# A change to a kernel

A Trainium2 kernel in Tile for eight cores. Each change is traced through the code before it is run; then its result is given, and at the end why.

## The inputs

From the reference program:

~~~python
kernel_name = 'mk_prb_d1_jaxref_r4_85c1eb'
~~~

The reference program's inputs, by name, type and shape, before any split over the cores:

~~~text
L0_attn_x: bfloat16 [4, 512, 512]
L0_attn_w_in: bfloat16 [512, 2320]
L0_attn_conv_w: bfloat16 [1280, 4]
L0_attn_conv_b: bfloat16 [1280]
L0_attn_dt_bias: bfloat16 [16]
L0_attn_A_log: bfloat16 [16]
L0_attn_D: bfloat16 [16]
L0_attn_norm_w: bfloat16 [1024]
L0_attn_w_out: bfloat16 [1024, 512]
L0_ffn_W1: bfloat16 [2048, 512]
L0_ffn_W2: bfloat16 [512, 2048]
L0_ffn_W3: bfloat16 [2048, 512]
~~~

## The kernel

This version passes the check below.

~~~python
import numpy as np
import ml_dtypes
import concourse.bass as bass
from concourse import mybir
from concourse.replica_groups import PhysicalAddress, get_dma_mask_from_physical, logical_to_physical_core_id
ACT = mybir.ActivationFunctionType
ALU = mybir.AluOpType
BF = mybir.dt.bfloat16
F32 = mybir.dt.float32
GROUPS = [list(range(8))]
ALL = ("core_a", "core_b", "hbm")
def input_shard_spec():
    return {
        "L0_attn_x": (("core_a", "core_b"), "hbm", None),
        "L0_ffn_W1": (ALL, None),
        "L0_ffn_W2": (ALL, None),
        "L0_ffn_W3": (ALL, None),
    }
def _hadamard(n):
    h = np.array([[1.0]], dtype=np.float32)
    while h.shape[0] < n:
        h = np.block([[h, h], [h, -h]])
    return h.astype(np.float32)
def _route(arm, rank):
    src = logical_to_physical_core_id(arm.logical, 0, trn_type="TRN2")
    dst = logical_to_physical_core_id(arm.logical - arm.logical % 8 + rank, 0, trn_type="TRN2")
    pa = PhysicalAddress.from_phys(dst)
    return dict(pid=pa.pnc, routing_id=pa.rid, dma_engine_mask=get_dma_mask_from_physical(src, dst))
def kernel(tc, ins, outs):
    nc = tc.nc
    x_d = ins["L0_attn_x"]
    w_in = ins["L0_attn_w_in"]
    conv_w = ins["L0_attn_conv_w"]
    conv_b = ins["L0_attn_conv_b"]
    dt_bias = ins["L0_attn_dt_bias"]
    A_log = ins["L0_attn_A_log"]
    D_d = ins["L0_attn_D"]
    norm_w = ins["L0_attn_norm_w"]
    w_out = ins["L0_attn_w_out"]
    W1 = ins["L0_ffn_W1"]
    W2 = ins["L0_ffn_W2"]
    W3 = ins["L0_ffn_W3"]
    out = outs[0]
    ti = np.arange(128)
    had = _hadamard(128)
    tab = np.concatenate([np.eye(128), ti[:, None] <= ti[None, :], ti[:, None] > ti[None, :], had], axis=1)
    tab_d = nc.inline_tensor(tab.astype(ml_dtypes.bfloat16), "fftab")
    from contextlib import ExitStack
    st = ExitStack()
    with st:
        P1 = st.enter_context(tc.sbuf_pool(name="p1", bufs=1))
        W = st.enter_context(tc.sbuf_pool(name="wk", bufs=3))
        SG = st.enter_context(tc.sbuf_pool(name="sg", bufs=6))
        PM = st.enter_context(tc.psum_pool(name="pm", bufs=1))
        PT = st.enter_context(tc.psum_pool(name="pt", bufs=1))
        def sb(shape, dt, name, tag=None):
            return P1.tile(shape, dt, name=name, tag=tag or name)
        turn = {"mm": [1, 2, 3, 4, 5], "tr": [0, 1]}
        def bank(kind):
            turn[kind].append(turn[kind].pop(0))
            return "%s%d" % (kind, turn[kind][-1])
        def mm_tile(tag=None):
            return PM.tile([128, 512], F32, name="mm", tag=tag or bank("mm"))
        def tr_tile():
            return PT.tile([128, 8, 128], BF, name="tr", tag=bank("tr"))
        ENG = mybir.EngineType
        wrm = sb([128, 128], BF, "wrm")
        nc.vector.memset(wrm[:], 0.0)
        xt = sb([128, 2, 512], BF, "xt")
        for c in range(2):
            nc.sync.dma_start(out=xt[:, c, :], in_=x_d[0, c * 128:(c + 1) * 128, :])
        sm = sb([10, 768], BF, "sm")
        nc.scalar.dma_start(out=sm[:, 0:512], in_=conv_w[:, :].rearrange("(b p) k -> b (p k)", p=128))
        ctab = sb([128, 512], BF, "ctab")
        nc.scalar.dma_start(out=ctab[:], in_=tab_d[:, :])
        nc.scalar.preload_act_table_set("natural_log_exp_and_others")
        nc.scalar.dma_start(out=sm[:, 512:640], in_=conv_b[:].rearrange("(b p) -> b p", p=128))
        dtb = sb([1, 16], BF, "dtb")
        nc.gpsimd.dma_start(out=dtb[:], in_=dt_bias[:].unsqueeze(0))
        alog = sb([128, 16], BF, "alog")
        nc.gpsimd.dma_start(out=alog[:], in_=A_log[:].partition_broadcast(128))
        nc.vector.memset(sm[:, 640:768], 0.0)
        nc.gpsimd.dma_start(out=sm[0:8, 640:768], in_=norm_w[:].rearrange("(b p) -> b p", p=128))
        wi = sb([128, 4, 2320], BF, "wi")
        wv = w_in[:, :].rearrange("(k p) e -> p k e", p=128)
        nc.sync.dma_start(out=wi[:, :, 2048:2320], in_=wv[:, :, 2048:2320])
        w1n = sb([128, 2, 512], BF, "w1n")
        nc.sync.dma_start(out=w1n[:], in_=W1[:, :].rearrange("(b p) d -> p b d", p=128))
        w3n = sb([128, 2, 512], BF, "w3n")
        nc.sync.dma_start(out=w3n[:], in_=W3[:, :].rearrange("(b p) d -> p b d", p=128))
        nc.sync.dma_start(out=wi[:, :, 1024:1536], in_=wv[:, :, 1024:1536])
        nc.sync.dma_start(out=wi[:, :, 1536:2048], in_=wv[:, :, 1536:2048])
        w2n = sb([64, 2048], BF, "w2n")
        wo = sb([128, 8, 512], BF, "wo")
        eps = sb([128, 4], F32, "eps")
        nc.vector.memset(eps[:], 1e-5)
        mv = sb([128, 3, 2], F32, "mv")
        nc.vector.memset(mv[:], 1.0)
        xh = sb([4, 512], BF, "xh")
        hf = sb([128, 1], F32, "hf")
        with tc.collective(replica_groups=GROUPS, shared_outs=[xh[:]], sems=1, stream="h") as cc:
            for arm in tc.SwitchCoreId([ENG.Pool], n=128):
                rank = arm.logical % 8
                nc.gpsimd.memset(hf[:], float(rank & 1))
                cc.remote_dma(xh[:], xt[124:128, 1, :], remote_sem=cc.sems[0], **_route(arm, rank ^ 1))
            cc.wait_inc(cc.sems[0], 16, acquire=[xh[:]])
        sh = sb([128, 1024], BF, "sh")
        ev = sb([128, 2, 8, 512], BF, "ev")
        wa = [sb([128, 8, 1024], BF, "wa%d" % i) for i in range(3)]
        def opened(outs, sems, stream):
            cm = tc.collective(replica_groups=GROUPS, shared_outs=[o[:] for o in outs], sems=sems, stream=stream)
            return cm, cm.__enter__()
        cm, cc = opened(wa[0:2], 2, "w")
        idb = ctab[:, 0:128]
        Tb = ctab[:, 128:256]
        Ub = ctab[:, 256:384]
        Hb = ctab[:, 384:512]
        Ob = sb([1, 128], BF, "Ob")
        nc.vector.memset(Ob[:], 1.0)
        Of = sb([128, 128], BF, "Of")
        nc.vector.memset(Of[:], 1.0)
        Dbc = sb([128, 16], BF, "Dbc")
        nc.gpsimd.dma_start(out=Dbc[:], in_=D_d[:].partition_broadcast(128))
        mhalf = sb([128, 4], F32, "mhalf")
        nc.vector.memset(mhalf[:], -0.5)
        def hv(ap):
            return ap.rearrange("p (h e) -> p h e", e=64)
        st.enter_context(tc.manual_schedule(engines={ENG.PE, ENG.Activation, ENG.DVE, ENG.Pool}))
        psm = mm_tile("mm0")
        def warm(n):
            for _ in range(n):
                nc.tensor.matmul(psm[:, 384:512], lhsT=wrm[:], rhs=wrm[:], start=True, stop=True)
        st6 = sb([128, 3, 6], F32, "st6")
        lnv = sb([128, 3], F32, "lnv")
        rstd = sb([128, 3], F32, "rstd")
        xn = sb([128, 2, 512], BF, "xn")
        xnh = sb([4, 512], BF, "xnh")
        def rstd_of(c, n):
            nc.scalar.activation(lnv[0:n, c:c + 1], mv[0:n, c, 1:2], ACT.Ln, bias=eps[0:n, 0:1])
            nc.scalar.activation(rstd[0:n, c:c + 1], lnv[0:n, c:c + 1], ACT.Exp, scale=-0.5)
        for c in range(2):
            nc.vector.bn_stats(st6[:, c, :], xt[:, c, :])
            nc.vector.bn_aggr(mv[:, c, :], st6[:, c, :])
            rstd_of(c, 128)
        warm(30)
        trs = tr_tile()
        tv = trs[:].rearrange("p a b -> p (a b)")
        cwv = sm[:, 0:512].rearrange("b (p k) -> b k p", k=4)
        for k in range(4):
            nc.tensor.transpose(tv[:, k * 10:(k + 1) * 10], cwv[:, k, :], idb[0:10, 0:10])
        cbc = sb([128, 50], F32, "cbc")
        warm(6)
        xnT = sb([128, 4, 260], BF, "xnT")
        trx = []
        for c in range(2):
            nc.vector.tensor_scalar(xn[:, c, :], xt[:, c, :], mv[:, c, 0:1], rstd[:, c:c + 1],
                                    ALU.subtract, ALU.mult)
            if c == 0:
                nc.vector.tensor_copy(cbc[:, 0:40], tv[:, 0:40])
            tr = tr_tile()
            for k in range(4):
                nc.tensor.transpose(tr[:, k, :], xn[:, c, k * 128:(k + 1) * 128], idb)
            warm(2)
            trx.append(tr)
        nc.vector.tensor_copy(xnT[:, :, 4:132], trx[0][:, 0:4, :])
        nc.scalar.copy(xnT[:, :, 132:260], trx[1][:, 0:4, :])
        nc.vector.bn_stats(st6[0:4, 2, :], xh[:])
        nc.vector.bn_aggr(mv[0:4, 2, :], st6[0:4, 2, :])
        A128 = sb([128, 16], F32, "A128")
        nc.scalar.activation(A128[:], alog[:], ACT.Exp)
        rstd_of(2, 4)
        for c in range(2):
            o = psm[:, c * 16:(c + 1) * 16]
            for k in range(4):
                nc.tensor.matmul(o, lhsT=xnT[:, k, 4 + c * 128:132 + c * 128], rhs=wi[:, k, 2304:2320],
                                 start=(k == 0), stop=False)
            nc.tensor.matmul(o, lhsT=Ob[0:1, :], rhs=dtb[0:1, :], start=False, stop=True)
            if c == 0:
                warm(2)
        dtr = sb([128, 32], F32, "dtr")
        nc.vector.tensor_copy(dtr[:], psm[:, 0:32])
        dab = sb([128, 32], F32, "dab")
        nc.scalar.activation(dab[:], dtr[:], ACT.Abs)
        nc.scalar.activation(dab[:], dab[:], ACT.Exp, scale=-1.0)
        nc.scalar.activation(dab[:], dab[:], ACT.Ln, bias=1.0)
        nc.vector.tensor_scalar(xnh[:], xh[:], mv[0:4, 2, 0:1], rstd[0:4, 2:3], ALU.subtract, ALU.mult)
        mine = sb([128, 3, 1024], BF, "mine")
        w1a, w3a, w2a = wa
        w2v = w2a[:].rearrange("p r (j d) -> p r j d", d=64)
        xp = sb([128, 10, 260], BF, "xp")
        def wprep(i):
            src = (w1n, w3n)[i]
            tr = tr_tile()
            for k in range(4):
                for b in range(2):
                    nc.tensor.transpose(tr[:, 2 * k + b, :], src[:, b, k * 128:(k + 1) * 128], idb)
            return tr[:].rearrange("p a b -> p (a b)")
        pj = {}
        def pmain(b):
            pj[b] = mm_tile()
            for k in range(4):
                nc.tensor.matmul(pj[b][:, 4:260], lhsT=wi[:, k, 1024 + b * 128:1152 + b * 128], rhs=xnT[:, k, 4:260],
                                 start=(k == 0), stop=(k == 3))
        def phalo(b):
            for k in range(4):
                nc.tensor.matmul(pj[b][:, 0:4], lhsT=wi[:, k, 1024 + b * 128:1152 + b * 128], rhs=xnT[:, k, 0:4],
                                 start=(k == 0), stop=(k == 3))
        def pevac(b, act):
            (nc.scalar.copy if act else nc.vector.tensor_copy)(xp[:, b, :], pj[b][:, 0:260])
        def proj(b, act=True):
            pj[b] = mm_tile()
            for k in range(4):
                nc.tensor.matmul(pj[b][:, 0:260], lhsT=wi[:, k, 1024 + b * 128:1152 + b * 128], rhs=xnT[:, k, :],
                                 start=(k == 0), stop=(k == 3))
            pevac(b, act)
        t1 = wprep(0)
        nc.scalar.copy(mine[:, 0, :], t1)
        pmain(8)
        trh = PM.tile([128, 8, 128], BF, name="trh", tag=bank("mm"))
        for k in range(4):
            nc.tensor.transpose(trh[:, k, 0:4], xnh[:, k * 128:(k + 1) * 128], idb[0:4, 0:4])
        nc.tensor.transpose(trh[:, 5, 0:10], sm[:, 512:640], idb[0:10, 0:10])
        nc.tensor.transpose(trh[:, 4, 0:10], sm[:, 640:768], idb[0:10, 0:10])
        t3 = wprep(1)
        rr = sb([128, 2, 512], BF, "rr")
        dt = sb([128, 2, 16], F32, "dt")
        dtf = dt[:].rearrange("p c h -> p (c h)")
        nc.vector.scalar_tensor_tensor(dtf, dtr[:], 0.0, dab[:], ALU.max, ALU.add)
        nc.vector.tensor_scalar(xnT[:, :, 0:4], trh[:, 0:4, 0:4], hf[:], None, ALU.mult)
        dtA = sb([128, 2, 16], F32, "dtA")
        nc.vector.scalar_tensor_tensor(dtA[:], dt[:], -1.0,
                                       A128[:].unsqueeze(1).to_broadcast([128, 2, 16]), ALU.mult, ALU.mult)
        dtAf = dtA[:].rearrange("p c h -> p (c h)")
        nw = sb([128, 10], F32, "nw")
        dtAp = sb([128, 32, 2], BF, "dtAp")
        nc.vector.tensor_copy(dtAp[:], dtAf.unsqueeze(2).to_broadcast([128, 32, 2]))
        phalo(8)
        pevac(8, True)
        nc.scalar.copy(mine[:, 1, :], t3)
        proj(9)
        R = sb([128, 2, 16, 128], BF, "R")
        Lm = sb([128, 2, 16, 128], BF, "Lm")
        def mkR(c, h0, n):
            (nc.gpsimd if c else nc.vector).tensor_tensor(
                R[:, c, h0:h0 + n, :].rearrange("p h (e t) -> p h e t", t=2),
                Tb.rearrange("p (e t) -> p e t", t=2).unsqueeze(1).to_broadcast([128, n, 64, 2]),
                dtAp[:, c * 16 + h0:c * 16 + h0 + n, :].unsqueeze(2).to_broadcast([128, n, 64, 2]), ALU.mult)
        mkR(0, 0, 8)
        inc0 = cc.remote_dma_broadcast_einops(wa[0][:], mine[:, 0, :], remote_sem=cc.sems[0], repeat="R p f -> S p R f")
        mkR(1, 0, 8)
        nc.vector.tensor_copy(nw[:], trh[:, 4, 0:10])
        nc.vector.tensor_copy(cbc[:, 40:50], trh[:, 5, 0:10])
        def expL(c, g):
            pm = mm_tile()
            nc.tensor.matmul(pm[:], lhsT=Ub, rhs=R[:, c, 4 * g:4 * g + 4, :].rearrange("p h l -> p (h l)"),
                             start=True, stop=True)
            nc.scalar.activation(Lm[:, c, 4 * g:4 * g + 4, :].rearrange("p h l -> p (h l)"), pm[:], ACT.Exp)
        decp = sb([128, 96, 2], BF, "decp")
        dtp = sb([128, 32, 2], BF, "dtp")
        ddp = sb([128, 32, 2], BF, "ddp")
        cd1 = decp[:, 48:64, :]
        cdp = decp[:, 32:48, :]
        elp = decp[:, 64:96, :]
        xc = sb([128, 10, 256], BF, "xc")
        accb = sb([128, 8, 256], BF, "accb")
        slot = {0: 0, 2: 2, 4: 4, 8: 6}
        def conv_dve(b0):
            T = P1.tile([128, 4, 2, 256], BF, name="T", tag=("t", "tmp")[b0 in (2, 4)])
            for k in range(4):
                for i in range(2):
                    b = b0 + i
                    nc.vector.tensor_scalar(T[:, k, i, :], xp[:, b, 1 + k:257 + k],
                                            cbc[:, k * 10 + b:k * 10 + b + 1],
                                            None if k else cbc[:, 40 + b:41 + b], ALU.mult,
                                            ALU.bypass if k else ALU.add)
            return b0, T
        def conv_sum(b0, T):
            Tf = T[:].rearrange("p k i l -> p (k i l)")
            nc.vector.tensor_tensor(Tf[:, 0:1024], Tf[:, 0:1024], Tf[:, 1024:2048], ALU.add)
            nc.vector.tensor_tensor(accb[:, slot[b0]:slot[b0] + 2, :].rearrange("p i l -> p (i l)"), Tf[:, 0:512],
                                    Tf[:, 512:1024], ALU.add)
        def conv_pool(b):
            acc = P1.tile([128, 256], F32, name="acc%d" % b, tag="acc%d" % b)
            tp = P1.tile([128, 256], F32, name="tapp", tag="tapp")
            for k in range(4):
                cw = cbc[:, k * 10 + b:k * 10 + b + 1].to_broadcast([128, 256])
                nc.gpsimd.tensor_tensor((tp if k else acc)[:], xp[:, b, 1 + k:257 + k], cw, ALU.mult)
                if k:
                    nc.gpsimd.tensor_tensor(acc[:], acc[:], tp[:], ALU.add)
            return acc[:]
        def silu(*blocks):
            for b in blocks:
                nc.scalar.activation(xc[:, b, :], acc[b], ACT.Silu, bias=cbc[:, 40 + b:41 + b])
        acc = {}
        mkR(0, 8, 8)
        proj(0, False)
        expL(0, 0)
        proj(1, False)
        proj(2)
        expL(0, 1)
        nc.vector.tensor_copy(dtp[:], dtf.unsqueeze(2).to_broadcast([128, 32, 2]))
        proj(3)
        expL(0, 2)
        inc1 = cc.remote_dma_broadcast_einops(wa[1][:], mine[:, 1, :], remote_sem=cc.sems[1], repeat="R p f -> S p R f")
        cc.wait_inc(cc.sems[0], inc0, acquire=[wa[0][:]])
        cc.wait_inc(cc.sems[1], inc1, acquire=[wa[1][:]])
        cm.__exit__(None, None, None)
        cm, cc = opened([sh], 1, "s")
        mkR(1, 8, 8)
        conv_sum(*conv_dve(0))
        nc.tensor.matmul(psm[:, 32:64], lhsT=Ub, rhs=dtAp[:, :, 0], start=True, stop=True)
        nc.tensor.matmul(psm[:, 64:96], lhsT=Of[:], rhs=dtAp[:, :, 0], start=True, stop=True)
        nc.tensor.matmul(psm[:, 96:128], lhsT=Tb, rhs=dtAp[:, :, 0], start=True, stop=True)
        nc.scalar.activation(decp[:], psm[:, 32:128].unsqueeze(2).to_broadcast([128, 96, 2]), ACT.Exp)
        turn["mm"].append(0)
        expL(0, 3)
        proj(6)
        acc[6] = conv_pool(6)
        proj(4)
        expL(1, 0)
        nc.scalar.dma_start(out=wi[:, :, 0:1024], in_=wv[:, :, 0:1024])
        nc.scalar.dma_start(out=w2n[:], in_=W2[:, :])
        nc.scalar.dma_start(out=wo[:], in_=w_out[:, :].rearrange("(b p) d -> p b d", p=128))
        proj(5)
        expL(1, 1)
        conv_sum(*conv_dve(2))
        proj(7)
        acc[7] = conv_pool(7)
        expL(1, 2)
        expL(1, 3)
        nc.scalar.preload_act_table_set("silu_and_others")
        conv_sum(*conv_dve(8))
        zs = sb([128, 2, 1024], BF, "zs")
        zp = {}
        def zact(c, j):
            nc.scalar.activation(zs[:, c, j * 512:(j + 1) * 512], zp[c, j][:], ACT.Silu)
        def zproj(c, j, later=False):
            pm = mm_tile()
            for k in range(4):
                nc.tensor.matmul(pm[:], lhsT=xnT[:, k, 4 + c * 128:132 + c * 128],
                                 rhs=wi[:, k, j * 512:(j + 1) * 512], start=(k == 0), stop=(k == 3))
            zp[c, j] = pm
            if not later:
                zact(c, j)
        Xt = sb([128, 2, 1024], BF, "Xt")
        Xd = sb([128, 2, 1024], BF, "Xd")
        Xdd = sb([128, 2, 1024], BF, "Xdd")
        stf = sb([128, 1024], BF, "stf")
        tmp = sb([128, 1024], BF, "tmpb", "w1n")
        stb = sb([128, 1024], BF, "stb", "w3n")
        sout = sb([128, 1024], BF, "sout")
        DX = sb([128, 2, 1024], BF, "DX")
        def skip(j):
            js = slice(j * 512, (j + 1) * 512)
            nc.gpsimd.tensor_tensor(
                DX[:, :, js].rearrange("p c (h e) -> p c h e", e=64),
                Xt[:, :, js].rearrange("p c (h e) -> p c h e", e=64),
                Dbc[:, 8 * j:8 * j + 8].unsqueeze(1).unsqueeze(3).to_broadcast([128, 2, 8, 64]), ALU.mult)
        def xtok(j):
            tr = tr_tile()
            for c in range(2):
                for b in range(4):
                    nc.tensor.transpose(tr[:, 4 * c + b, :], xc[:, 4 * j + b, c * 128:(c + 1) * 128], idb)
            def evac():
                (nc.scalar.copy if j else nc.vector.tensor_copy)(Xt[:, :, j * 512:(j + 1) * 512], tr[:].rearrange("p (c b) e -> p c (b e)", c=2))
            return evac
        def scale_tok(dst, j, f):
            for c in range(2):
                js = slice(j * 512, (j + 1) * 512)
                nc.vector.tensor_tensor(
                    dst[:, c, js].rearrange("p (h e t) -> p h e t", h=8, t=2),
                    Xt[:, c, js].rearrange("p (h e t) -> p h e t", h=8, t=2),
                    f[:, c * 16 + 8 * j:c * 16 + 8 * j + 8, :].unsqueeze(2).to_broadcast([128, 8, 32, 2]), ALU.mult)
        def state(j):
            js = slice(j * 512, (j + 1) * 512)
            pa = mm_tile()
            nc.tensor.matmul(pa[:], lhsT=Btok[:, 0, :], rhs=Xdd[:, 0, js], start=True, stop=True)
            pb = mm_tile()
            nc.tensor.matmul(pb[:], lhsT=Btok[:, 1, :], rhs=Xdd[:, 1, js], start=True, stop=True)
            nc.scalar.copy(stf[:, js], pa[:])
            nc.scalar.copy(stb[:, js], pb[:])
            nc.vector.tensor_tensor(tmp[:, js].rearrange("p (h e t) -> p h e t", h=8, t=2),
                                    stf[:, js].rearrange("p (h e t) -> p h e t", h=8, t=2),
                                    cd1[:, 8 * j:8 * j + 8, :].unsqueeze(2).to_broadcast([128, 8, 32, 2]), ALU.mult)
            nc.vector.tensor_tensor(sout[:, js], tmp[:, js], stb[:, js], ALU.add)
        def silu_dve(b0, n):
            i0 = slot[b0]
            nc.scalar.activation(xc[:, b0:b0 + n, :], accb[:, i0:i0 + n, :], ACT.Silu)
        Btok = sb([128, 2, 128], BF, "Btok")
        Gm = sb([128, 2, 128], BF, "Gm")
        def gram():
            pg = mm_tile()
            for c in range(2):
                nc.tensor.matmul(pg[:, c * 128:(c + 1) * 128], lhsT=xc[:, 8, c * 128:(c + 1) * 128],
                                 rhs=xc[:, 9, c * 128:(c + 1) * 128], start=True, stop=True)
            tr = tr_tile()
            for c in range(2):
                nc.tensor.transpose(tr[:, c, :], xc[:, 8, c * 128:(c + 1) * 128], idb)
            def evac():
                nc.vector.tensor_tensor(Gm[:], pg[:, 0:256].rearrange("p (c l) -> p c l", c=2),
                                        Tb.unsqueeze(1).to_broadcast([128, 2, 128]), ALU.mult)
                nc.vector.tensor_copy(Btok[:], tr[:, 0:2, :])
            return evac
        def mkM(c):
            (nc.vector, nc.gpsimd)[c].tensor_tensor(Lm[:, c, :, :], Lm[:, c, :, :],
                                                    Gm[:, c, :].unsqueeze(1).to_broadcast([128, 16, 128]), ALU.mult)
        hT = sb([128, 16, 256], BF, "hT", "R")
        sgs, ups = {}, {}
        def ffn_mm(r, w):
            pp = mm_tile()
            for i in range(2):
                for k in range(4):
                    nc.tensor.matmul(pp[:, i * 256:(i + 1) * 256],
                                     lhsT=w[:, r, k * 256 + i * 128:k * 256 + i * 128 + 128],
                                     rhs=xnT[:, k, 4:260], start=(k == 0), stop=(k == 3))
            return pp
        def gate(r):
            pp = ffn_mm(r, w1a)
            sgs[r] = SG.tile([128, 512], BF, name="sg", tag="sg")
            nc.scalar.activation(sgs[r][:], pp[:], ACT.Silu)
        def up(r):
            pp = ffn_mm(r, w3a)
            ups[r] = W.tile([128, 512], BF, name="up", tag="up")
            nc.scalar.copy(ups[r][:], pp[:])
        def hmul(r):
            nc.vector.tensor_tensor(hT[:, 2 * r:2 * r + 2, :].rearrange("p a b -> p (a b)"), ups[r][:], sgs[r][:],
                                    ALU.mult)
        S0 = sh
        S1 = sb([128, 1024], BF, "S1")
        y = sb([128, 2, 1024], BF, "y", "w2n")
        t = sb([128, 2, 1024], BF, "t")
        ssq = sb([128, 2], F32, "ssq")
        rs2 = sb([128, 2], F32, "rs2")
        junk = sb([128, 1024], BF, "junk", "ta")
        yT = sb([128, 8, 256], BF, "yT", "Xdd")
        yo = sb([128, 2, 1024], BF, "yo", "tmp")
        yl = sb([128, 2, 1024], BF, "yl", "xp")
        def yoff(c):
            for j in range(2):
                js = slice(j * 512, (j + 1) * 512)
                pm = mm_tile()
                nc.tensor.matmul(pm[:], lhsT=xc[:, 9, c * 128:(c + 1) * 128], rhs=(S0, S1)[c][:, js],
                                 start=True, stop=True)
                nc.scalar.copy(yo[:, c, js], pm[:])
        def yloc(c):
            for j in range(2):
                pm = mm_tile()
                for h in range(8):
                    hh = 8 * j + h
                    nc.tensor.matmul(pm[:, h * 64:(h + 1) * 64], lhsT=Lm[:, c, hh, :],
                                     rhs=Xd[:, c, hh * 64:(hh + 1) * 64], start=True, stop=True)
                nc.scalar.copy(yl[:, c, j * 512:(j + 1) * 512], pm[:])
        def yskip(c):
            nc.gpsimd.tensor_tensor(yl[:, c, :], yl[:, c, :], DX[:, c, :], ALU.add)
        def yadd(c):
            nc.vector.tensor_tensor(t[:, c, :].rearrange("p (h e t) -> p h e t", h=16, t=2),
                                    yo[:, c, :].rearrange("p (h e t) -> p h e t", h=16, t=2),
                                    elp[:, c * 16:c * 16 + 16, :].unsqueeze(2).to_broadcast([128, 16, 32, 2]), ALU.mult)
            nc.vector.tensor_tensor(t[:, c, :], t[:, c, :], yl[:, c, :], ALU.add)
            nc.vector.tensor_tensor(y[:, c, :], t[:, c, :], zs[:, c, :], ALU.mult)
        def ysquare(c):
            nc.scalar.activation(junk[:], y[:, c, :], ACT.Square, accum_out=ssq[:, c:c + 1])
        def rnorm(c):
            nc.vector.scalar_tensor_tensor(ssq[:, c:c + 1], ssq[:, c:c + 1], 1.0 / 1024.0, eps[:, 0:1],
                                           ALU.mult, ALU.add)
            nc.gpsimd.tensor_tensor(rs2[:, c:c + 1], ssq[:, c:c + 1], mhalf[:, 0:1], ALU.pow)
        def yscale(c):
            nc.vector.tensor_scalar(y[:, c, :], y[:, c, :], rs2[:, c:c + 1], None, ALU.mult)
        def ytr(c):
            tr = tr_tile()
            for b in range(8):
                nc.tensor.transpose(tr[:, b, :], y[:, c, b * 128:(b + 1) * 128], idb)
            nc.vector.tensor_tensor(yT[:, :, c * 128:(c + 1) * 128], tr[:],
                                    nw[:, 0:8].unsqueeze(2).to_broadcast([128, 8, 128]), ALU.mult)
        w2t = sb([128, 1024], BF, "w2t")
        ta = sb([128, 1024], BF, "ta")
        tb = sb([128, 1024], BF, "tb")
        def w2tr():
            tr = tr_tile()
            trv = tr[:].rearrange("p a b -> p (a b)")
            for j in range(16):
                nc.tensor.transpose(trv[:, j * 64:(j + 1) * 64], w2n[:, j * 128:(j + 1) * 128], idb[0:64, 0:64])
            nc.scalar.copy(w2t[:], trv)
        def had():
            for g in range(2):
                pm = mm_tile()
                nc.tensor.matmul(pm[:], lhsT=Hb, rhs=w2t[:, g * 512:(g + 1) * 512], start=True, stop=True)
                nc.scalar.activation(ta[:, g * 512:(g + 1) * 512], pm[:], ACT.Copy, scale=float(1.0 / np.sqrt(2048.0)))
        def fly(src, dst, s, eng=nc.vector):
            n = 1024 // (2 * s)
            sv = src.rearrange("p (n t s) -> p n t s", n=n, t=2)
            dv = dst.rearrange("p (n t s) -> p n t s", n=n, t=2)
            eng.tensor_tensor(dv[:, :, 0, :], sv[:, :, 0, :], sv[:, :, 1, :], ALU.add)
            eng.tensor_tensor(dv[:, :, 1, :], sv[:, :, 0, :], sv[:, :, 1, :], ALU.subtract)
        silu_dve(0, 4)
        gate(0)
        silu_dve(8, 2)
        gate(1)
        silu(6)
        gate(2)
        gate(3)
        gate(4)
        conv_sum(*conv_dve(4))
        ex = xtok(0)
        gate(5)
        eg = gram()
        eg()
        nc.vector.tensor_tensor(ddp[:], decp[:, 0:32, :], dtp[:], ALU.mult)
        ex()
        mkM(1)
        scale_tok(Xdd, 0, ddp)
        silu_dve(4, 2)
        silu(7)
        up(0)
        scale_tok(Xd, 0, dtp)
        hmul(0)
        up(1)
        mkM(0)
        xtok(1)()
        skip(0)
        skip(1)
        hmul(1)
        scale_tok(Xdd, 1, ddp)
        up(2)
        w2tr()
        zproj(0, 0)
        scale_tok(Xd, 1, dtp)
        hmul(2)
        state(0)
        state(1)
        for arm in tc.SwitchCoreId([ENG.Pool], n=128):
            cc.remote_dma(sh[:], sout[:], remote_sem=cc.sems[0], **_route(arm, (arm.logical % 8) ^ 1))
        cc.wait_inc(cc.sems[0], 16, acquire=[sh[:]])
        cm.__exit__(None, None, None)
        cm, cc = opened([w2a], 1, "w2")
        had()
        yloc(0)
        fly(ta[:], tb[:], 512)
        fly(tb[:], ta[:], 256)
        up(3)
        fly(ta[:], tb[:], 128)
        fly(tb[:], mine[:, 2, :], 64)
        hmul(3)
        inc = cc.remote_dma_broadcast_einops(w2a[:], mine[:, 2, :], remote_sem=cc.sems[0],
                                             repeat="R p f -> S p R f")
        cc.wait_inc(cc.sems[0], inc, acquire=[w2a[:]])
        cm.__exit__(None, None, None)
        cm, cc = opened([ev], 5, "o")
        yskip(0)
        zproj(0, 1)
        yloc(1)
        yskip(1)
        nc.gpsimd.tensor_tensor(rr[:], xt[:], xn[:], ALU.add)
        up(4)
        hmul(4)
        nc.vector.tensor_scalar(decp[:, 32:96, :].rearrange("p (g c h) t -> p g c h t", g=2, c=2)[:, :, 0, :, :],
                                decp[:, 32:96, :].rearrange("p (g c h) t -> p g c h t", g=2, c=2)[:, :, 0, :, :],
                                hf[:], None, ALU.mult)
        nc.vector.tensor_tensor(S1[:].rearrange("p (h e t) -> p h e t", h=16, t=2),
                                S0[:].rearrange("p (h e t) -> p h e t", h=16, t=2),
                                cdp.unsqueeze(2).to_broadcast([128, 16, 32, 2]), ALU.mult)
        nc.vector.tensor_tensor(S1[:], S1[:], stf[:], ALU.add)
        yoff(0)
        zproj(1, 0)
        up(5)
        hmul(5)
        yadd(0)
        zproj(1, 1)
        yoff(1)
        gate(6)
        ysquare(0)
        up(6)
        yadd(1)
        rnorm(0)
        yscale(0)
        hmul(6)
        gate(7)
        ysquare(1)
        up(7)
        hmul(7)
        oo = sb([128, 2, 512], BF, "oo")
        pieces = ((0, 0, 256), (0, 256, 256), (1, 0, 256), (1, 256, 256))
        accs = {}
        def down(p, at=None, fn=None):
            c, d0, dn = p
            accs[p] = mm_tile()
            for b in range(16):
                if b == at:
                    fn()
                nc.tensor.matmul(accs[p][:, 0:dn], lhsT=hT[:, b, c * 128:(c + 1) * 128],
                                 rhs=w2v[:, d0 // 64:(d0 + dn) // 64, b, :], start=(b == 0), stop=False)
        def proj_out(p):
            c, d0, dn = p
            ds = slice(d0, d0 + dn)
            for b in range(8):
                nc.tensor.matmul(accs[p][:, 0:dn], lhsT=yT[:, b, c * 128:(c + 1) * 128], rhs=wo[:, b, ds],
                                 start=False, stop=(b == 7))
            nc.vector.tensor_tensor(oo[:, c, ds], accs[p][:, 0:dn], rr[:, c, ds], ALU.add)
        def mid0():
            ytr(0)
            rnorm(1)
            yscale(1)
        down(pieces[0], 11, mid0)
        down(pieces[1], 13, lambda: ytr(1))
        for p in pieces[:2]:
            proj_out(p)
        for p in pieces[2:]:
            down(p)
            proj_out(p)
        ov = out[:, :, :].rearrange("b (h c p) d -> p c (b h) d", h=2, c=2, p=128)
        parts = [(p, 1, 8) for p in pieces[:-1]] + [(pieces[-1], 1, 4), (pieces[-1], 4, 8)]
        for arm in tc.SwitchCoreId([ENG.Pool], n=128):
            rank = arm.logical % 8
            base = arm.logical - rank
            if rank == 0:
                cc.wait_entry_barrier(synchronizes=[])
                for i, ((c, d0, dn), r0, r1) in enumerate(parts):
                    n = sum(bin(get_dma_mask_from_physical(
                        logical_to_physical_core_id(base + r, 0, trn_type="TRN2"),
                        logical_to_physical_core_id(base, 0, trn_type="TRN2"))).count("1") for r in range(r0, r1))
                    cc.wait_inc(cc.sems[i], n, acquire=[ev[:, c, r0:r1, d0:d0 + dn]])
            else:
                for i, ((c, d0, dn), r0, r1) in enumerate(parts):
                    if r0 <= rank < r1:
                        cc.remote_dma(ev[:, c, rank, d0:d0 + dn], oo[:, c, d0:d0 + dn], remote_sem=cc.sems[i],
                                      **_route(arm, 0))
        cm.__exit__(None, None, None)
        pid = nc.sync.partition_id()
        with tc.If(pid == 0):
            for c, d0, dn in pieces:
                ds = slice(d0, d0 + dn)
                nc.sync.dma_start(out=ov[:, c, 0, ds], in_=oo[:, c, ds])
                for p, r0, r1 in parts:
                    if p == (c, d0, dn):
                        nc.sync.dma_start(out=ov[:, c, r0:r1, ds], in_=ev[:, c, r0:r1, ds])
~~~

## The check

Each version is built for the chip and then run in the instruction-level simulator with its race detector on. The run must end, and the outputs must be finite and agree with the reference within bounds. A version can fail by a data race, a semaphore race, a deadlock, NaN or inf, wrong values, a read of memory that it has not written, or a refusal by the build. The simulator fills memory that was never written with NaN and refuses most reads of bytes that still belong to an earlier tile. Tile gives a tile its slot at its first write; tiles of one tag take their slots in the order in which the code first writes them, while other ready work may be reordered; a deadlock over slots is found when the kernel is built.

## Change 1, to the kernel above

~~~diff
--- before.py
+++ after.py
@@ -169,6 +169,13 @@
         A128 = sb([128, 16], F32, "A128")
         nc.scalar.activation(A128[:], alog[:], ACT.Exp)
         rstd_of(2, 4)
+        def wprep(i, ks=range(4), tr=None):
+            src = (w1n, w3n)[i]
+            tr = tr or tr_tile()
+            for k in ks:
+                for b in range(2):
+                    nc.tensor.transpose(tr[:, 2 * k + b, :], src[:, b, k * 128:(k + 1) * 128], idb)
+            return tr
         for c in range(2):
             o = psm[:, c * 16:(c + 1) * 16]
             for k in range(4):
@@ -176,7 +183,7 @@
                                  start=(k == 0), stop=False)
             nc.tensor.matmul(o, lhsT=Ob[0:1, :], rhs=dtb[0:1, :], start=False, stop=True)
             if c == 0:
-                warm(2)
+                t1 = wprep(0, range(2))
         dtr = sb([128, 32], F32, "dtr")
         nc.vector.tensor_copy(dtr[:], psm[:, 0:32])
         dab = sb([128, 32], F32, "dab")
@@ -188,13 +195,6 @@
         w1a, w3a, w2a = wa
         w2v = w2a[:].rearrange("p r (j d) -> p r j d", d=64)
         xp = sb([128, 10, 260], BF, "xp")
-        def wprep(i):
-            src = (w1n, w3n)[i]
-            tr = tr_tile()
-            for k in range(4):
-                for b in range(2):
-                    nc.tensor.transpose(tr[:, 2 * k + b, :], src[:, b, k * 128:(k + 1) * 128], idb)
-            return tr[:].rearrange("p a b -> p (a b)")
         pj = {}
         def pmain(b):
             pj[b] = mm_tile()
@@ -213,8 +213,8 @@
                 nc.tensor.matmul(pj[b][:, 0:260], lhsT=wi[:, k, 1024 + b * 128:1152 + b * 128], rhs=xnT[:, k, :],
                                  start=(k == 0), stop=(k == 3))
             pevac(b, act)
-        t1 = wprep(0)
-        nc.scalar.copy(mine[:, 0, :], t1)
+        wprep(0, range(2, 4), t1)
+        nc.scalar.copy(mine[:, 0, :], t1[:].rearrange("p a b -> p (a b)"))
         pmain(8)
         trh = PM.tile([128, 8, 128], BF, name="trh", tag=bank("mm"))
         for k in range(4):
@@ -236,7 +236,7 @@
         nc.vector.tensor_copy(dtAp[:], dtAf.unsqueeze(2).to_broadcast([128, 32, 2]))
         phalo(8)
         pevac(8, True)
-        nc.scalar.copy(mine[:, 1, :], t3)
+        nc.scalar.copy(mine[:, 1, :], t3[:].rearrange("p a b -> p (a b)"))
         proj(9)
         R = sb([128, 2, 16, 128], BF, "R")
         Lm = sb([128, 2, 16, 128], BF, "Lm")
@@ -523,7 +523,7 @@
         scale_tok(Xdd, 1, ddp)
         up(2)
         w2tr()
-        zproj(0, 0)
+        zproj(0, 0, later=True)
         scale_tok(Xd, 1, dtp)
         hmul(2)
         state(0)
@@ -534,6 +534,7 @@
         cm.__exit__(None, None, None)
         cm, cc = opened([w2a], 1, "w2")
         had()
+        zact(0, 0)
         yloc(0)
         fly(ta[:], tb[:], 512)
         fly(tb[:], ta[:], 256)
@@ -601,9 +602,10 @@
             rnorm(1)
             yscale(1)
         down(pieces[0], 11, mid0)
-        down(pieces[1], 13, lambda: ytr(1))
-        for p in pieces[:2]:
-            proj_out(p)
+        down(pieces[1])
+        proj_out(pieces[0])
+        ytr(1)
+        proj_out(pieces[1])
         for p in pieces[2:]:
             down(p)
             proj_out(p)
~~~

### Trace

1. The diff, hunk by hunk.
- Hunk 1 moves `wprep` up and gives it `ks` and `tr` arguments. It now returns the tile, and it touches `w1n`, `w3n`, `idb` and the PT tags tr0/tr1.
- Hunk 2 replaces `warm(2)` between the two dt groups by `t1 = wprep(0, range(2))`.
- Hunk 3 removes the old definition of `wprep`.
- Hunk 4 finishes the tile with `wprep(0, range(2, 4), t1)` and rearranges `t1[:]` at the ACT copy into `mine[:, 0, :]`.
- Hunk 5 does the same rearrange for `t3`.
- Hunk 6 makes `zproj(0, 0, later=True)`, so the Silu is not issued at that place.
- Hunk 7 issues `zact(0, 0)` after `had()`.
- Hunk 8 reorders the tail to `down(pieces[1])`, `proj_out(pieces[0])`, `ytr(1)`, `proj_out(pieces[1])`.

2. Hunks 1 and 3: names and tags. `w1n`, `w3n`, `tr_tile` and `idb` are all bound above the new place. The tr ring starts at [0, 1]: `trs` takes tr0, `trx[0]` tr1, `trx[1]` tr0, `t1` tr1 and `t3` tr0. No `tr_tile()` call lies between the old and the new place of `t1`, so tags are as before. The earlier tr1 tile, `trx[0]`, is last read by `nc.vector.tensor_copy(xnT[:, :, 4:132], trx[0][:, 0:4, :])`, which is written before the first transpose of `t1`, so its release does not depend on later code. `tr = tr or tr_tile()` receives either None or a tile object.

3. Hunk 2: does removing the warm matmuls or adding transposes disturb `psm`? The group for c=0 ends with `stop=True` before the four transposes k=0,1, b=0,1, which write slots 0 to 3 of tr1, a different bank. The c=1 group then starts with `start=(k == 0)` on columns 16:32. Its start clears bits, not the data in columns 0:16, and c=0 is already complete. `warm` writes columns 384:512, whose values nothing reads, so its removal takes no producer away. The transposes wait on the `w1n` DMA, which waits on nothing that PE produces.

4. Hunks 4 and 5: is the whole tile written before the copy? k=0,1 fill slots 0..3 and k=2,3 fill slots 2*2+0 to 2*3+1, that is 4..7. The Trainium skill's PSUM page says that a PE transpose of 2-byte elements clears the bank's bits and overwrites, leaving other data. So slots 0..3 survive the later half, and each run of 128 bf16 is even and aligned. The ACT copy reads 1024 columns after all eight. `t3[:]` carries the rearrange that the function used to return. These close.

5. Hunk 6: how long does `zp[0,0]` now hold its bank? The mm pool has `bufs=1` and one tag per bank, and `bank("mm")` rotates the list. The ring is [1,2,3,4,5] up to `turn["mm"].append(0)`. The calls before the append are `pmain(8)` mm1, `trh` mm2, `proj(9)` mm3, `proj(0)` mm4, `expL(0,0)` mm5, `proj(1)` mm1, `proj(2)` mm2, `expL(0,1)` mm3, `proj(3)` mm4, `expL(0,2)` mm5. That is two full turns, so the list is [1,2,3,4,5] and becomes [1,2,3,4,5,0].

6. The calls after the append are `expL(0,3)` mm1, `proj(6)` mm2, `proj(4)` mm3, `expL(1,0)` mm4, `proj(5)` mm5, `expL(1,1)` mm0, `proj(7)` mm1, `expL(1,2)` mm2, `expL(1,3)` mm3. Then come `gate(0)` mm4, `gate(1)` mm5, `gate(2)` mm0, `gate(3)` mm1, `gate(4)` mm2, `gate(5)` mm3, `gram` mm4, `up(0)` mm5, `up(1)` mm0, `up(2)` mm1. `w2tr` uses the tr ring. `zproj(0, 0, later=True)` therefore takes mm2.

7. Who asks for mm2 next? `state(0)` takes mm3 and mm4, and `state(1)` takes mm5 and mm0. `had()` takes mm1 for g=0 and mm2 for g=1. The ring has six banks and the sixth tile after `zproj(0,0)` is the second of `had`. Its first write is `nc.tensor.matmul(pm[:], lhsT=Hb, rhs=w2t[:, g * 512:(g + 1) * 512], start=True, stop=True)` with g=1, and it needs the only mm2 slot.

8. When is mm2 released? The tile `zp[0,0]` is read only by `nc.scalar.activation(zs[:, c, j * 512:(j + 1) * 512], zp[c, j][:], ACT.Silu)`, which `zact(0, 0)` now issues after `had()` returns. Could Activation run it before `had`'s second activation? The code opens `tc.manual_schedule(engines={ENG.PE, ENG.Activation, ENG.DVE, ENG.Pool})`, so ACT keeps the written order. The Trainium skill's ScalarE queue is also strict FIFO. On ACT the order is `had` g=0, `had` g=1, then `zact(0,0)`.

9. The cycle: `had`'s g=1 matmul on PE waits for the slot of mm2. The slot waits for `zact(0,0)`. `zact(0,0)` stands behind `had`'s g=1 activation on ACT, and that activation reads the result of the g=1 matmul. No other reader or other slot breaks it, since `bufs=1`. In the earlier version the Silu preceded `state(0)`, so mm2 was free by then.

10. Hunk 8: `proj_out(pieces[0])` and `proj_out(pieces[1])` have c=0 and read `yT[:, b, 0:128]`, written by `ytr(0)` inside `mid0` during `down(pieces[0])`. `ytr(1)` writes columns 128:256, first read by pieces[2], later. The accumulators lie in two different banks and `ytr(0)`, `ytr(1)` keep their order in the tr ring. This hunk closes. `zs[:, 0, 0:512]` is read by `yadd(0)`, after `zact(0,0)` in the text, so the data order would also hold if the slot did.

11. Weighing: the split of `wprep` and the tail reorder are sound. The deferred Silu is not: with six banks, the sixth allocation after `zproj(0,0)` reuses its bank before the reader is issued. The cycle is certain on every schedule that keeps PE and ACT in written order, and a deadlock over slots is found at build, before any value is computed. The forecast is a deadlock on tag mm2.

Verdict before the run: it deadlocks (chance of passing: 3 in 100).

### Result

The version deadlocked.

~~~text
concourse.bass_interp.DeadlockException: Deadlock detected!
Tile mm_1084 (needed by I-1085, InstMatmult from kernel.py::487) is waiting for a slot of tag 'mm2' of pool 'pm' (bufs=1); all of that tag's slots are held by mm_924.
If the tiles on a line above must be live at the same time, raise bufs= for their tag or give some of them another tag.
Core 0, ins I-1086, InstActivation from kernel.py::488 deadlocked waiting for instruction I-1085, InstMatmult from kernel.py::487 to complete in instruction I-1086
Core 0, ins I-1087, InstActivation from kernel.py::336 deadlocked waiting for instruction I-1086, InstActivation from kernel.py::488 to start in instruction I-1087
Core 0, ins I-1089, InstMatmult from kernel.py::450 deadlocked waiting for instruction I-1085, InstMatmult from kernel.py::487 to start in instruction I-1089
Core 0, ins I-1090, InstMatmult from kernel.py::450 deadlocked waiting for instruction I-1089, InstMatmult from kernel.py::450 to start in instruction I-1090
Core 0, ins I-1091, InstMatmult from kernel.py::450 deadlocked waiting for instruction I-1089, InstMatmult from kernel.py::450 to start in instruction I-1091
Core 0, ins I-1093, InstMatmult from kernel.py::450 deadlocked waiting for instruction I-1092, InstMatmult from /opt
~~~

## Trying a fix

Steps 7 to 9 already found this fault: mm_924 is the tile of `zproj(0, 0, later=True)`, mm_1084 is the second tile of `had()`, and I-1087 is the Silu of `zact(0, 0)`, queued behind I-1086, which needs I-1085. The Silu must precede `had()`.

~~~diff
--- before.py
+++ after.py
@@ -534,6 +534,6 @@
         cm.__exit__(None, None, None)
         cm, cc = opened([w2a], 1, "w2")
+        zact(0, 0)
         had()
-        zact(0, 0)
         yloc(0)
         fly(ta[:], tb[:], 512)
~~~

The Silu then follows only the `state` copies on Activation and needs only finished projection matmuls, so mm2 is free before the g=1 matmul. The bank rotation is unchanged, and the Silu still stays deferred past both `state` calls. No space is added. A fault hidden behind the deadlock could lie in the split `wprep` or the reordered tail, but both read complete tiles in written order, so that risk is small. Chance of passing: 94 in 100.

The patched version passed the check.

The pass confirms that the slot cycle is gone; it does not test any hunk alone, and the patched version was not run on a chip. The patch cures the fault and gives up only the deferral past `had()`. "The Silu must precede `had()`" is too strong: only the g=1 activation has to follow it, so a place between the two rounds of `had()` would also break the cycle.

## Why change 1 failed

The rule comes from the message: with `bufs=1`, a tile waits until the holder of its tag is released, and that release needs the holder's last read. In the starting kernel, `zproj(0, 0)` issued its Silu inside the call, before `state(0)`, so the read stood on ACT ahead of both activations of `had()` and `mm2` was free in time.

On a chip. The build stops while the instructions are being ordered, so no program exists and nothing reaches a chip.

The trace in hindsight. The forecast was right. Steps 5 to 9 decided it: the recount of the ring and the order on ACT agree with the message. The split `wprep` and the reordered tail, closed in steps 2 to 4 and 10, also stand in the patched version, so its pass agrees with them without testing either alone. The trace named no second fault, and the run showed none.

To carry over. When the read of a tile is deferred in a manually ordered kernel, count the later tiles of its ring: on the reading engine's queue, the read must come before anything that waits, directly or through another engine, for the tile that reuses its slot.
